# A change to a kernel

A Trainium2 kernel in raw Bass. Each change is traced through the code before it is run; then its result is given, and at the end why.

## The inputs

The reference program's inputs, by name, type and shape:

~~~text
x: float32 [8, 128, 256]
ctx_2048: float32 [8, 128, 256]
L0_attn_w_qkv: float32 [256, 768]
L0_attn_w_o: float32 [256, 256]
L0_xattn_ssm_kernel: float32 [16, 256]
L0_xattn_D: float32 [16]
L0_ffn_w_gate: float32 [1024, 256]
L0_ffn_w_up: float32 [1024, 256]
L0_ffn_w_down: float32 [256, 1024]
L0_ffn_ln_weight: float32 [1024]
L1_attn_Wx: float32 [96, 256]
L1_attn_Wdt: float32 [256, 64]
L1_attn_bdt: float32 [256]
L1_attn_A_log: float32 [256, 16]
L1_attn_D: float32 [256]
L1_xattn_ln_w: float32 [256]
L1_xattn_ln_b: float32 [256]
L1_xattn_wq: float32 [2048, 256]
L1_xattn_wq_scale: float32 []
L1_xattn_q_in_scale: float32 [256]
L1_xattn_wqx: float32 [2048, 256]
L1_xattn_wqx_scale: float32 []
L1_xattn_qx_in_scale: float32 [256]
L1_xattn_wk: float32 [1024, 256]
L1_xattn_wk_scale: float32 []
L1_xattn_k_in_scale: float32 [256]
L1_xattn_wv: float32 [1024, 256]
L1_xattn_wv_scale: float32 []
L1_xattn_v_in_scale: float32 [256]
L1_xattn_w_kv_x: float32 [2048, 256]
L1_xattn_qln_w: float32 [128]
L1_xattn_qln_b: float32 [128]
L1_xattn_kln_w: float32 [128]
L1_xattn_kln_b: float32 [128]
L1_xattn_qxln_w: float32 [128]
L1_xattn_qxln_b: float32 [128]
L1_xattn_kxln_w: float32 [128]
L1_xattn_kxln_b: float32 [128]
L1_xattn_wproj: float32 [256, 4096]
L1_xattn_proj_w_scale: float32 []
L1_xattn_proj_in_scale: float32 []
L1_xattn_proj_smooth: float32 [4096]
L1_ffn_router_w: float32 [16, 256]
L1_ffn_w_gate: float32 [16, 256, 176]
L1_ffn_w_up: float32 [16, 256, 176]
L1_ffn_w_down: float32 [16, 176, 256]
L1_ffn_sh_gate: float32 [256, 704]
L1_ffn_sh_up: float32 [256, 704]
L1_ffn_sh_down: float32 [704, 256]
L1_ffn_sh_gate_w: float32 [256, 1]
~~~

## The kernel

This version passes the check below. Parts that the changes do not touch are left out, as marked.

~~~python
import math
from contextlib import ExitStack
import concourse.bass as bass
from concourse import mybir
ALU = mybir.AluOpType
ACT = mybir.ActivationFunctionType
AX = mybir.AxisListType
F32 = mybir.dt.float32
BF16 = mybir.dt.bfloat16
U16 = mybir.dt.uint16
B, S, D = 8, 128, 256
P = 128
# ... lines 13 to 18 left out
DTR, NST = 64, 16
# ... lines 20 to 23 left out
MC = -(-FM // P)
# ... lines 25 to 32 left out
def wait(eng, sem, n):
    if n > 0:
        eng.wait_ge(sem, n)
# ... lines 36 to 45 left out
    def take(self, shape, dt=F32):
        n = math.prod(shape)
        words = n if dt == F32 else (n + 1) // 2
        ap = self.t[:, self.at:self.at + words]
        self.at += words
        if dt != F32:
            ap = ap.bitcast(dt)
        if len(shape) == 2:
            ap = ap.rearrange("p (a b) -> p a b", b=shape[1])
        if len(shape) == 3:
            ap = ap.rearrange("p (a b c) -> p a b c", b=shape[1], c=shape[2])
        return ap
# ... lines 58 to 75 left out
        self.ps = ctx.enter_context(nc.psum_tensor("ps", [P, 8, 512], F32))
# ... lines 77 to 180 left out
def attention(k):
    a, ps = k.a, k.ps
    A = Arena(k.arena)
# ... lines 184 to 306 left out
    def scalar(act, link):
        def values(b):
            act.wait_ge(qkv_psum, b + 1)
            wait(act, mixed, 2 * (b - 1))
            act.copy(v1[:, b % 2 * NH0:(b % 2 + 1) * NH0, 0:HD0],
                     ps[:, 1, 0:D].rearrange("p (h d) -> p h d", d=HD0)).then_inc(v_ready, 1)
        def turned_qk(b):
            act.wait_ge(qkT_psum, b + 1)
            wait(act, scores, 2 * b)
            act.copy(qkT.rearrange("p (e c) t -> p e (c t)", e=2), ps[:, 2:4, :]).then_inc(qkT_ready, 1)
# ... lines 317 to 320 left out
        def turned_p(b, g):
            act.wait_ge(pT_psum, 2 * b + g + 1)
            wait(act, mixed, 2 * b + g - 1)
            act.copy(pT[:, g * HH:(g + 1) * HH, :].rearrange("p (a h) t -> p a (h t)", a=2),
                     ps[:, 4 + 2 * g:6 + 2 * g, :]).then_inc(pT_ready, 1)
        def turned_mix(b, g):
            act.wait_ge(mixed, 2 * b + g + 1)
            wait(act, backed, 2 * (b - 1) + g + 1)
            act.copy(oU[:, g, :], ps[:, 4 + 2 * g, 0:2 * P]).then_inc(oU_ready, 1)
        def turned_o(b):
            act.wait_ge(oT_psum, b + 1)
            wait(act, out_psum, b)
            act.copy(oT.rearrange("p c t -> p (c t)"), ps[:, 1, D:2 * D]).then_inc(oT_ready, 1)
# ... lines 334 to 486 left out
    a, ps = k.a, k.ps
# ... lines 488 to 491 left out
    A = Arena(k.arena)
# ... lines 493 to 630 left out
def ffn(k):
    a, ps = k.a, k.ps
    A = Arena(k.arena)
# ... lines 634 to 742 left out
    def scalar(act, link):
        def front(b):
            act.wait_ge(xqT_psum, b + 1)
            wait(act, up_psum, b - 1)
            act.copy(xqT[b % 2].rearrange("p c t -> p (c t)"),
# ... lines 748 to 763 left out
        def turned(b):
            act.wait_ge(hqT_psum, b + 1)
            wait(act, down_psum, b - 1)
            act.copy(hqT[b % 2].rearrange("p c t -> p (c t)"),
# ... lines 768 to 780 left out
            if b + 2 < B:
                quantise_x(b + 2)
            if b:
                square(b - 1)
            if b in (3, 5):
                act.wait_ge(sq_done, b)
                k.proj.square(act, 12 + b // 4, k.junk)
                act.wait_ge(k.proj.squared, 13 + b // 4)
        rounded(0)
        rounded(1)
        turned(0)
        square(B - 1)
        for b in range(B):
            if b:
                turned(b)
            if b + 2 < B:
                rounded(b + 2)
    def tensor(pe):
        pe.wait_ge(k.ternary_ready, 3)
        def front(b):
            pe.wait_ge(xq_ready, b + 1)
            wait(pe, silu_ready, b - 1)
            for c in range(KC):
                last = pe.transpose(ps[:, GATE[b % 2], 0:P].bitcast(BF16)[:, c * P:(c + 1) * P],
                                    xq[b % 2][:, c * P:(c + 1) * P], k.ident_bf[:, :])
            last.then_inc(xqT_psum, 1)
        def project(b, w, bank, done):
            for n in range(2):
                for c in range(KC):
                    last = pe.matmul(ps[:, bank + n, :], xqT[b % 2][:, c, :], w[:, c, n * 512:n * 512 + 512],
                                     start=(c == 0), stop=(c == KC - 1))
            last.then_inc(done, 1)
        front(0)
        for b in range(B):
            pe.wait_ge(xqT_ready, b + 1)
            project(b, gate, GATE[b % 2], gate_psum)
            if b == 0:
                pe.wait_ge(k.x_done, 2)
            if b + 1 < B:
                front(b + 1)
            wait(pe, h_raw, b - 1)
            project(b, up, UP[b % 2], up_psum)
        def turn(b):
            pe.wait_ge(hq_ready, b + 1)
            wait(pe, hqT_ready, b - 1)
            for c in range(FC):
                last = pe.transpose(ps[:, 4 + b % 2, :].bitcast(BF16)[:, c * P:(c + 1) * P],
                                    hq[b % 2][:, c * P:(c + 1) * P], k.ident_bf[:, :])
            last.then_inc(hqT_psum, 1)
        turn(0)
        for b in range(B):
            if b + 1 < B:
                turn(b + 1)
            pe.wait_ge(hqT_ready, b + 1)
            if b < 2:
                pe.wait_ge(h_raw, B - 1)
            wait(pe, added, b - 1)
            for c in range(FC):
                last = pe.matmul(ps[:, 6 + b % 2, 0:D], hqT[b % 2][:, c, :], down[:, c, :], start=(c == 0),
                                 stop=(c == FC - 1))
            last.then_inc(down_psum, 1)
    def gpsimd(pool, link):
        def root(n, first, last):
            some = slice(first, last)
            pool.wait_ge(sq_done, last)
            link(pool.tensor_scalar(hms[:, some], ss[:, some], 1.0 / FF, 1e-6, ALU.mult, ALU.add))
            pool.tensor_tensor(hr[:, some], hms[:, some], minus_half[:, some], ALU.pow).then_inc(rms_ready, 1)
        link(pool.memset(minus_half, -0.5))
        pool.wait_ge(lnw_loaded, 16)
        for b in range(B):
            pool.wait_ge(h_raw, b + 1)
            pool.tensor_tensor(h[b], raw[b % 2], lnw, ALU.mult).then_inc(h_ready, 1)
            if b == FIRST:
                root(0, 0, FIRST)
        root(1, FIRST, B)
    return {"sync": sync, "vector": vector, "scalar": scalar, "tensor": tensor, "gpsimd": gpsimd}
def scan(k):
    a, ps = k.a, k.ps
    N = B * S
    A = Arena(k.arena)
# ... lines 861 to 867 stand in the diff
    unsplit = [A.take([k.proj.SPLIT]), k.XN[:, 0:k.proj.SPLIT // D, :].rearrange("p b d -> p (b d)")]
    A = Arena(k.arena, 15080)
    wx = A.take([KC, DTR + 2 * NST])
    bdt, dskip = A.take([KC]), A.take([KC])
    decay = A.take([KC, NST])
    one = A.take([2 * NST])
    assert A.at <= 15360, A.at
    pick = k.skip_bf[:, :]
    wdt = Arena(k.arena, 18432).take([D])
    w = k.proj
    dt_rows = state[1]
    R0, R1 = DTR, DTR + 2 * NST
    K3 = 3 * 2 * NST
    rest = state[0][R0:R1, :]
    high = state[1][R0:R1, 0:N // 2].bitcast(BF16)
    middle = state[1][R0:R1, N // 2:].bitcast(BF16)
    tmp = [read[0], read[1]]
    acc = k.XN.rearrange("p b d -> p (b d)").rearrange("p (c n) -> p c n", c=KC)
    w_loaded = k.sem("sc_w_loaded")
    low_psum = k.sem("sc_low_psum")
    low_ready = k.sem("sc_low_ready")
    dt_psum = k.sem("sc_dt_psum")
    dt_abs = k.sem("sc_dt_abs")
    dt_relu = k.sem("sc_dt_relu")
    dt_log = k.sem("sc_dt_log")
    dt_ready = k.sem("sc_dt_ready")
    acc_ready = k.sem("sc_acc_ready")
    parts_ready = k.sem("sc_parts_ready")
    pick_ready = k.sem("sc_pick_ready")
    b_psum = k.sem("sc_b_psum")
    c_psum = k.sem("sc_c_psum")
    dA_ready = k.sem("sc_dA_ready")
    dBx_ready = k.sem("sc_dBx_ready")
    state_ready = k.sem("sc_state_ready")
    c_taken = k.sem("sc_c_taken")
    read0_ready = k.sem("sc_read0_ready")
    read1_ready = k.sem("sc_read1_ready")
    summed = k.sem("sc_summed")
    out_psum = k.sem("sc_out_psum")
# ... lines 907 to 912 stand in the diff
                         (bdt, a["bdt"].rearrange("p c o -> p (c o)")),
                         (dskip, a["D1"].rearrange("p c o -> p (c o)")),
                         (decay, a["A_log"])):
            sp.dma_start(dst, src).then_inc(w_loaded, 16)
    def vector(dve, link):
        k.norm_vector(dve, link, 6, early=B - 1)
        for t in dA:
            last = dve.memset(t.rearrange("p (b s) -> p b s", s=S)[:, :, 0:1], 0.0)
        link(last)
        k.cross_constants(dve, link)
        def softplus(c):
            dve.wait_ge(dt_log, c + 1)
            dve.wait_ge(dt_relu, c + 1)
            dve.tensor_tensor(dt[:, c, :], dt[:, c, :], tmp[c], ALU.add).then_inc(dt_ready, 1)
        def scaled(c):
            dve.wait_ge(dt_ready, c + 1)
            link(dve.tensor_tensor(dtx[:, c, :], dt[:, c, :], k.XT[:, c, :], ALU.mult))
        dve.wait_ge(low_psum, 2)
        rows = banks(6)[R0:R1, :]
        link(dve.tensor_copy(high, rows))
        link(dve.tensor_tensor(rest, rows, high, ALU.subtract))
        link(dve.tensor_copy(middle, rest))
        dve.tensor_copy(parts[0:2 * NST, :], high)
        dve.tensor_copy(parts[2 * NST:4 * NST, :], middle)
        dve.tensor_tensor(parts[4 * NST:6 * NST, :], rest, middle, ALU.subtract).then_inc(parts_ready, 1)
        for c in range(KC):
            dve.wait_ge(dt_abs, c + 1)
# ... lines 940 to 954 stand in the diff
            dve.tensor_tensor_scan(state[c], dA[c], product, 0.0, ALU.mult, ALU.add).then_inc(state_ready, 1)
# ... lines 956 to 963 stand in the diff
        dve.scalar_tensor_tensor(acc[:, 0, :], k.XT[:, 0, :], dskip[:, 0:1], banks(4), ALU.mult,
                                 ALU.add).then_inc(acc_ready, 1)
        for j in range(2):
            half = slice(512 * j, 512 * j + 512)
            dve.wait_ge(summed, len(STEPS) + j)
            dve.scalar_tensor_tensor(acc[:, 1, half], k.XT[:, 1, half], dskip[:, 1:2], ps[:, 6 + j, :], ALU.mult,
                                     ALU.add).then_inc(acc_ready, 1)
        for j in range(4):
            if j == 2:
                k.norm_apply(dve, link, 7, k.X, [0])
            dve.wait_ge(out_psum, j + 1)
            last = dve.tensor_tensor(k.X[:, 2 * j:2 * j + 2, :].rearrange("p b d -> p (b d)"),
                                     k.X[:, 2 * j:2 * j + 2, :].rearrange("p b d -> p (b d)"),
                                     ps[:, j, :], ALU.add)
            if j == 0:
                link(last)
                k.norm_stats(dve, link, k.X, [0])
        link(last)
        dve.sem_inc(k.x_done, 1)
    def scalar(act, link):
        k.norm_scalar(act, 6)
        act.wait_ge(w_loaded, 80)
        link(act.activation(decay, decay, ACT.Exp))
        link(act.activation(decay, decay, ACT.Copy, scale=-1.0))
        k.turn_scalar(act, 2)
        for i in range(14, 16):
            w.square(act, i, k.junk)
        for j in range(2):
            act.wait_ge(low_psum, j + 1)
            act.copy(dt_rows[0:DTR, 512 * j:512 * j + 512], ps[0:DTR, 6 + j, :]).then_inc(low_ready, 1)
        for c in range(KC):
            act.wait_ge(dt_psum, c + 1)
            act.activation(tmp[c], banks(2 + 2 * c), ACT.Abs, bias=bdt[:, c:c + 1]).then_inc(dt_abs, 1)
            act.wait_ge(dt_abs, c + 1)
            link(act.activation(tmp[c], tmp[c], ACT.Exp, scale=-1.0))
        for c in range(KC):
            act.activation(tmp[c], tmp[c], ACT.Ln, bias=1.0).then_inc(dt_log, 1)
        for i, (n, c) in enumerate(STEPS):
            if i < 2:
                act.wait_ge(dt_ready, i + 1)
            wait(act, state_ready, i - 1)
            act.activation(dA[i % 2].rearrange("p (b s) -> p b s", s=S)[:, :, 1:],
                           dt[:, c, :].rearrange("p (b s) -> p b s", s=S)[:, :, 1:], ACT.Exp,
                           scale=decay[:, c, n:n + 1]).then_inc(dA_ready, 1)
            if i < len(w.chunks):
                w.split_scalar(act, i, unsplit[i % 2])
# ... lines 1010 to 1016 stand in the diff
        for j in range(2):
            pe.wait_ge(k.xt_ready, 10 + 2 * j)
            for c in range(KC):
                last = pe.matmul(ps[0:R1, 6 + j, :], wx[:, c, :], k.XT[:, c, 512 * j:512 * j + 512], start=(c == 0),
                                 stop=(c == KC - 1))
            last.then_inc(low_psum, 1)
        for c in range(KC):
            for j in range(2):
                if c == 0:
                    pe.wait_ge(low_ready, j + 1)
                last = pe.matmul(ps[:, 2 + 2 * c + j, :], wdt[0:DTR, c * P:(c + 1) * P],
                                 dt_rows[0:DTR, 512 * j:512 * j + 512], start=True, stop=True)
            last.then_inc(dt_psum, 1)
        def spread(n, first, bank, done):
            for j in range(2):
                last = pe.matmul(ps[:, bank + j, :], pick[0:K3, first + n:first + n + 1].broadcast_to([K3, P]), parts[0:K3, 512 * j:512 * j + 512],
                                 start=True, stop=True)
            last.then_inc(done, 1)
        def accumulate(i):
            n, c = STEPS[i]
            pe.wait_ge(read1_ready if c else read0_ready, n + 1)
            for j in range(2):
                last = pe.matmul(ps[:, 4 + 2 * c + j, :], k.ident[:, :], read[i % 2][:, 512 * j:512 * j + 512],
                                 start=(n == 0), stop=(n == NST - 1), skip_group_check=True)
                if i == len(STEPS) - 1:
                    last.then_inc(summed, 1)
            if i < len(STEPS) - 1:
# ... lines 1044 to 1061 stand in the diff
            for c in range(KC):
                last = pe.transpose(ps[:, b // 2, (b % 2) * D + c * P:(b % 2) * D + (c + 1) * P],
                                    acc[:, c, b * S:(b + 1) * S], k.ident[:, :])
            if b % 2:
                last.then_inc(out_psum, 1)
    def gpsimd(pool, link):
        M = 2 * NST
        pool.tensor_tensor(one[0:K3, :], k.ident[0:K3, 0:M], k.ident[0:K3, M:2 * M], ALU.add).then_inc(pick_ready, 1)
        pool.wait_ge(pick_ready, 1)
        pool.tensor_tensor(one[0:K3, :], one[0:K3, :], k.ident[0:K3, 2 * M:3 * M], ALU.add).then_inc(pick_ready, 1)
        pool.wait_ge(pick_ready, 2)
        pool.tensor_copy(pick[0:K3, :], one[0:K3, :]).then_inc(pick_ready, 1)
        w.total_pool(pool, link)
        for i, (n, c) in enumerate(STEPS):
            if i < len(w.chunks):
                w.split_pool(pool, i, unsplit[i % 2])
# ... lines 1078 to 1084 stand in the diff
    ORDER = ("q", "qx", "k", "v")
    COLS = {"q": NQ * HD, "qx": NQ * HD, "k": G * HD, "v": G * HD}
    SPLIT = 1024
    RANGE = 60000.0
    def __init__(self, k):
        self.k = k
        self.base, at = {}, 0
        for m in ("q", "k", "v", "qx"):
            self.base[m] = at
            at += KC * self.COLS[m]
        self.kvx_at = at
        self.ct = k.CT[:, :, :].rearrange("p c n -> p (c n)")
        self.kvx = k.wide[:, at:at + KC * 2 * G * HD].rearrange("p (c n) -> p c n", c=KC)
        self.in_scale = k.sb("in_scale", [P, KC, 4])
        self.w_scale = k.sb("w_scale", [P, 4])
        self.proj_scale = k.sb("proj_scale", [P, 2])
        self.norm2 = k.sb("norm2", [P, 24])
        self.norm2_all = k.sb("norm2_all", [P, 24])
        self.total = k.sb("total", [P, 9])
        self.ranged = k.sb("ranged", [P, 9])
        self.factor = k.sb("factor", [P, KC, 4])
        self.head_mean = k.sb("head_mean", [P, 12, G])
        self.loaded = k.sem("pw_loaded")
        self.proj_loaded = k.sem("pw_proj_loaded")
        self.squared = k.sem("pw_squared")
        self.meaned = k.sem("pw_meaned")
        self.centred = k.sem("pw_centred")
        self.summed = k.sem("pw_summed")
        self.factors_ready = k.sem("pw_factors_ready")
        self.scaled = k.sem("pw_scaled")
        self.split = k.sem("pw_split")
        self.centring = [self.raw(m, c)[:, n:n + G * HD] for m in ("q", "qx", "k") for c in range(KC)
                         for n in range(0, self.COLS[m], G * HD)]
        self.centring += [self.kvx[:, c, 0:G * HD] for c in range(KC)]
        self.chunks = [(k.wide, self.base[m] + c * self.COLS[m] + n, self.factor[:, c, j:j + 1])
                       for j, m in enumerate(self.ORDER) for c in range(KC)
                       for n in range(0, self.COLS[m], self.SPLIT)]
        self.chunks += [(k.wide, n, self.ranged[:, 4:5])
                        for n in range(self.kvx_at, self.kvx_at + KC * 2 * G * HD, self.SPLIT)]
        self.chunks += [(self.ct, n, self.ranged[:, 5:6]) for n in range(0, KC * B * S, self.SPLIT)]
        self.chunks += [(k.side, n, self.ranged[:, 6:7]) for n in range(0, 2 * NQ * D, self.SPLIT)]
    def raw(self, m, c):
        at = self.base[m] + c * self.COLS[m]
        return self.k.wide[:, at:at + self.COLS[m]]
    def parts(self, tensor, at):
        lo = at // self.SPLIT * self.SPLIT
        both = tensor[:, lo:lo + self.SPLIT].bitcast(mybir.dt.float16)
        return both[:, at - lo:self.SPLIT], both[:, self.SPLIT + at - lo:]
    def load(self, sp):
        a = self.k.a
        sp.dma_start(self.in_scale[:, :, :], a["in_scales"]).then_inc(self.loaded, 16)
        sp.dma_start(self.w_scale[:, :], a["w_scales"].broadcast_to([P, 4])).then_inc(self.loaded, 16)
        sp.dma_start(self.proj_scale[:, :], a["proj_scales"].broadcast_to([P, 2])).then_inc(self.loaded, 16)
        for m in self.ORDER:
            w = self.k.wide[:, self.base[m]:self.base[m] + KC * self.COLS[m]].rearrange("p (c n) -> p c n", c=KC)
            sp.dma_start(w, a["w" + m].rearrange("(c p) n -> p c n", p=P)).then_inc(self.loaded, 16)
        sp.dma_start(self.kvx, a["w_kv_x"].rearrange("(c p) n -> p c n", p=P)).then_inc(self.loaded, 16)
    def load_proj(self, sp):
        sp.dma_start(self.k.side[:, :].rearrange("p (c n) -> p c n", n=D),
                     self.k.a["wproj"].rearrange("(c p) n -> p c n", p=P)).then_inc(self.proj_loaded, 16)
    def square(self, act, i, junk):
        if i == 0:
            act.wait_ge(self.centred, 10)
        if i == 8:
            act.wait_ge(self.centred, len(self.centring))
            act.wait_ge(self.k.ctx_loaded, 32)
        if i == 12:
            act.wait_ge(self.proj_loaded, 16)
        wait(act, self.squared, i)
        if i < 8:
            m, c = self.ORDER[i // 2], i % 2
            n = self.COLS[m]
            act.activation(junk[:, 0:n], self.raw(m, c), ACT.Square, scale=self.in_scale[:, c, i // 2:i // 2 + 1],
                           accum_out=self.norm2[:, i:i + 1]).then_inc(self.squared, 1)
        elif i < 12:
            src = self.kvx[:, i % 2, :] if i < 10 else self.k.CT[:, i % 2, :]
            act.activation(junk[:, 0:src.shape[1]], src, ACT.Square,
                           accum_out=self.norm2[:, i:i + 1]).then_inc(self.squared, 1)
        else:
            act.activation(junk, self.k.side[:, 2048 * (i - 12):2048 * (i - 11)], ACT.Square,
# ... lines 1165 to 1176 left out
    def total_pool(self, pool, link):
# ... lines 1178 to 1180 left out
        pool.partition_all_reduce(n2[:, :], self.norm2[:, :], P,
                                  bass.bass_isa.ReduceOp.add).then_inc(self.summed, 1)
        pool.wait_ge(self.summed, 1)
# ... lines 1184 to 1199 left out
    def split_scalar(self, act, i, tmp):
# ... lines 1201 to 1205 left out
        act.mul(tmp, tensor[:, at:at + self.SPLIT], scale).then_inc(self.scaled, 1)
        act.wait_ge(self.scaled, 2 * i + 1)
        act.copy(self.parts(tensor, at)[0], tmp).then_inc(self.scaled, 1)
    def split_pool(self, pool, i, tmp):
        tensor, at, _ = self.chunks[i]
        hi, lo = self.parts(tensor, at)
        pool.wait_ge(self.scaled, 2 * i + 2)
        pool.tensor_tensor(lo, tmp, hi, ALU.subtract).then_inc(self.split, 1)
class Moe:
# ... lines 1215 to 1217 left out
    def __init__(self, k, at):
# ... lines 1219 to 1254 left out
        self.scaled = k.sem("mo_scaled")
# ... lines 1256 to 1270 left out
    def home(self, up, u):
        if not up:
            return self.k.wide, KC * P * u
        for tensor, at, u0, n in self.homes[1:]:
            if u0 <= u < u0 + n:
                return tensor, at + KC * P * (u - u0)
    def chunk(self, v):
        u = self.PAIR * (v // 2)
        tensor, at = self.home(v % 2, u)
        return tensor[:, at:at + self.words(u, self.PAIR)]
    def parts(self, up, u):
        u0 = u // self.PAIR * self.PAIR
        tensor, at = self.home(up, u0)
        n = self.words(u0, self.PAIR)
        both = tensor[:, at:at + n].bitcast(mybir.dt.float16)
# ... lines 1286 to 1339 left out
    def scale(self, dve, v):
# ... lines 1341 to 1346 left out
        dve.tensor_scalar(self.unsplit(v)[:, 0:c.shape[1]], c, self.ranged[:, v % 2:v % 2 + 1], None,
                          ALU.mult).then_inc(self.scaled, 1)
    def high_part(self, act, v):
        c = self.chunk(v)
        n = c.shape[1]
        act.wait_ge(self.scaled, v + 1)
        act.copy(c.bitcast(mybir.dt.float16)[:, 0:n], self.unsplit(v)[:, 0:n]).then_inc(self.high, 1)
# ... lines 1354 to 1356 left out
        both = c.bitcast(mybir.dt.float16)
# ... lines 1358 to 1385 left out
    def take_turned(self, act, h, r, out):
# ... lines 1387 to 1390 left out
        act.copy(self.xT, out).then_inc(self.xt_copied, 1)
        act.copy(self.xhi[h][:, :, 2 * r * S:(2 * r + 2) * S].rearrange("p c (b s) -> p c b s", b=2),
# ... lines 1393 to 1457 left out
def cross(k):
    a, ps, w, moe = k.a, k.ps, k.proj, k.moe
    NG, QH, KH = 4 * B, 8, 4
    BLK = MAXB * HD
    A = Arena(k.arena)
# ... lines 1463 to 1582 left out
    def tensor(pe):
# ... lines 1584 to 1706 left out
        blocks.spread(pe, 0)
# ... lines 1708 to 1710 left out
        blocks.spread(pe, 1)
# ... lines 1712 to 1852 left out
    def scalar(act, link):
# ... lines 1854 to 1896 left out
        def take_pT(g, t):
# ... lines 1898 to 1900 left out
            act.copy(flat(pT[t]), ps[:, 4 + t, :]).then_inc(pT_ready, 1)
# ... lines 1902 to 2001 left out
class Blocks:
    COMB_BANK, OUT_BANK = 6, 4
    def __init__(self, k):
        self.k, self.moe, self.ps = k, k.moe, k.ps
        A = Arena(k.arena, 1920)
# ... lines 2007 to 2034 left out
    def spread(self, pe, n):
        moe, (h, j), m = self.moe, self.order[n], self.rows(n)
        if j == 0:
            pe.wait_ge(moe.combT_ready, 2 * h + 2)
            pe.wait_ge(moe.pick_ready, 3)
        wait(pe, self.gated_ready, n)
        pe.matmul(self.ps[0:m, self.COMB_BANK, :], moe.pick[0:49, j * P:j * P + m], moe.combT[h][0:49], start=True,
                  stop=True).then_inc(self.comb_psum, 1)
# ... lines 2043 to 2079 left out
def experts(k):
    ps, moe, blocks = k.ps, k.moe, k.blocks
    SPARE = ps[:, 7, :]
    N = 2 * MC
    def tensor(pe):
        for n in range(N):
            if n > 2:
                blocks.project(pe, n, 0)
            if n > 1:
                blocks.spread(pe, n)
# ... lines 2090 to 2101 left out
        blocks.lower(pe, N - 1)
    def vector(dve, link):
        for n in range(N):
# ... lines 2105 to 2121 left out
    def scalar(act, link):
# ... lines 2123 to 2125 left out
        for n in range(N):
# ... lines 2127 to 2181 left out
def kernel(**inputs):
# ... lines 2183 to 2190 left out
    arrays = {
# ... lines 2192 to 2197 left out
        "pick": np.repeat(np.concatenate([np.eye(32, NST), np.eye(32, NST), np.eye(NST)]).astype(f32), P, axis=1),
# ... lines 2199 to 2240 left out
~~~

## The check

Each version is built for the chip and then run in the instruction-level simulator with its race detector on. The run must end, and the outputs must be finite and agree with the reference within bounds. A version can fail by a data race, a semaphore race, a deadlock, NaN or inf, wrong values, a read of memory that it has not written, or a refusal by the build. The simulator fills memory that was never written with NaN and refuses most reads of bytes that still belong to an earlier tile.

## Change 1, to the kernel above

~~~diff
--- before.py
+++ after.py
@@ -861,7 +861,7 @@
     dt = A.take([KC, N])
     dtx = A.take([KC, N])
     dA = [A.take([N]) for _ in range(2)]
-    dBx, c_copy = A.take([N]), A.take([N])
+    c_copy = A.take([N])
     state = [A.take([N]) for _ in range(2)]
     read = [A.take([N]) for _ in range(2)]
     parts = A.take([N], BF16)
@@ -907,6 +907,8 @@
     STEPS = [(n, c) for n in range(NST) for c in range(KC)]
     def banks(i):
         return ps[:, i:i + 2, :].rearrange("p a b -> p (a b)")
+    def home(n, c):
+        return 2 * ((n + c) % 2)
     def sync(sp):
         sp.wait_ge(k.x_done, 2)
         for dst, src in ((wx, a["Wx"].rearrange("(c p) n -> p c n", p=P)), (wdt[0:DTR], a["Wdt"]),
@@ -940,15 +942,13 @@
             dve.tensor_scalar(dt[:, c, :], banks(2 + 2 * c), bdt[:, c:c + 1], 0.0, ALU.add,
                               ALU.max).then_inc(dt_relu, 1)
         softplus(0)
+        softplus(1)
         scaled(0)
+        scaled(1)
         for i, (n, c) in enumerate(STEPS):
-            if i == 1:
-                softplus(1)
-                scaled(1)
-            dve.wait_ge(b_psum, n + 1)
-            wait(dve, state_ready, i - 1)
-            product = banks(0) if c else dBx
-            dve.tensor_tensor(product, dtx[:, c, :], banks(0), ALU.mult).then_inc(dBx_ready, 1)
+            product = banks(home(n, c))
+            dve.wait_ge(b_psum, i + 1)
+            dve.tensor_tensor(product, dtx[:, c, :], product, ALU.mult).then_inc(dBx_ready, 1)
             dve.wait_ge(dBx_ready, i + 1)
             dve.wait_ge(dA_ready, i + 1)
             wait(dve, read1_ready if c else read0_ready, n)
@@ -956,8 +956,8 @@
             if c:
                 dve.wait_ge(state_ready, i + 1)
                 dve.wait_ge(c_taken, n + 1)
-                wait(dve, summed, i - 1)
-                dve.tensor_tensor(read[1], state[1], banks(2), ALU.mult).then_inc(read1_ready, 1)
+                wait(dve, summed, 2 * n - 1)
+                dve.tensor_tensor(read[1], state[1], banks(home(n, 0)), ALU.mult).then_inc(read1_ready, 1)
         dve.wait_ge(k.xt_psum, 12)
         dve.wait_ge(w.split, len(w.chunks))
         dve.wait_ge(summed, len(STEPS) - 1)
@@ -1010,7 +1010,7 @@
             if c:
                 act.wait_ge(c_psum, n + 1)
                 wait(act, read0_ready, n)
-                act.copy(c_copy, banks(2)).then_inc(c_taken, 1)
+                act.copy(c_copy, banks(home(n, 0))).then_inc(c_taken, 1)
     def tensor(pe):
         k.turn_tensor(pe, 3, 2)
         pe.wait_ge(w_loaded, 80)
@@ -1044,18 +1044,24 @@
                 last.then_inc(summed, 1)
         pe.wait_ge(pick_ready, 3)
         pe.wait_ge(parts_ready, 1)
-        spread(0, 0, 0, b_psum)
+        spread(0, 0, home(0, 0), b_psum)
         pe.wait_ge(dt_relu, 2)
-        spread(0, NST, 2, c_psum)
+        spread(0, 0, home(0, 1), b_psum)
         for n in range(NST):
+            if n:
+                accumulate(2 * n - 1)
+            pe.wait_ge(state_ready, 2 * n + 1)
+            spread(n, NST, home(n, 0), c_psum)
+            if n:
+                accumulate(2 * n - 2)
             if n + 1 < NST:
                 pe.wait_ge(state_ready, 2 * n + 2)
-                spread(n + 1, 0, 0, b_psum)
+                spread(n + 1, 0, home(n + 1, 0), b_psum)
                 pe.wait_ge(read1_ready, n + 1)
                 pe.wait_ge(c_taken, n + 1)
-                spread(n + 1, NST, 2, c_psum)
-            accumulate(2 * n)
-            accumulate(2 * n + 1)
+                spread(n + 1, 0, home(n + 1, 1), b_psum)
+        accumulate(len(STEPS) - 2)
+        accumulate(len(STEPS) - 1)
         for b in range(B):
             if b in (0, 4):
                 pe.wait_ge(acc_ready, 2 + b // 4)
@@ -1078,7 +1084,7 @@
             if c == 0:
                 pool.wait_ge(c_taken, n + 1)
                 pool.wait_ge(state_ready, i + 1)
-                wait(pool, summed, i - 1)
+                wait(pool, summed, 2 * n)
                 pool.tensor_tensor(read[0], state[0], c_copy, ALU.mult).then_inc(read0_ready, 1)
     return {"sync": sync, "vector": vector, "scalar": scalar, "tensor": tensor, "gpsimd": gpsimd}
 class Projections:
~~~

### Trace

1. Hunks in diff order.
 - Arena: `dBx` goes, so `c_copy`, `state`, `read`, `parts` and the first `unsplit` move down 1024 words.
 - `home(n, c)`: new local, returns PSUM pair 0 or 2.
 - Vector: `softplus(1)` and `scaled(1)` precede the loop; the product is formed in place in `banks(home(n, c))`; `b_psum` is waited at i + 1; `wait(dve, state_ready, i - 1)` goes; `read[1]` waits `summed` 2n - 1 and reads `banks(home(n, 0))`.
 - Scalar: `c_copy` reads `banks(home(n, 0))`.
 - Tensor: one B spread per step, one C spread per n, accumulates reordered.
 - Pool: `read[0]` waits `summed` at 2n.

2. Arena. With `Arena(k.arena)` taken as starting at word 0, the words are: `dt` 0-2048, `dtx` to 4096, `dA` to 6144, `c_copy` to 7168, `state` to 9216, `read` to 11264, `parts` to 11776, `unsplit` to 12800. The old end was 13824, and the separate arena at 15080 does not move. Do the moved buffers meet earlier users? `high`, `rest` and `dt_rows` are written only after `low_psum`, whose matmul needs `xt_ready` and follows the earlier Tensor work; `tmp` is written after `dt_psum`, and `unsplit` in the step loop. The prefetch lines of other phases are left out; the printed lines show no new overlap. `dBx` has no remaining use.

3. Bank schedule. n even gives `home(n,0)` = 0 and `home(n,1)` = 2; n odd gives 2 and 0. Thus `home(n+1,0)` equals `home(n,1)`, and `home(n+1,1)` equals `home(n,0)`. `b_psum` counts: B(0,0) makes 1, B(0,1) makes 2, B(1,0) makes 3, B(1,1) makes 4. The loop emits B(n+1,0) before B(n+1,1), so the count is i + 1 for step i, matching `dve.wait_ge(b_psum, i + 1)`.

4. First trips on Tensor. B(0,0) goes to banks 0-1. After `pe.wait_ge(dt_relu, 2)`, B(0,1) goes to banks 2-3, whose dt values were read by ScalarE (`dt_abs`, which Vector waits for) and then by Vector (`dt_relu`). That read is closed.
 At n = 0 the engine waits `state_ready` 1 and spreads C(0) into 0-1: scan 0 has finished with that product. It waits `state_ready` 2 and spreads B(1,0) into 2-3: scan 1 is done. It waits `read1_ready` 1 and `c_taken` 1 and spreads B(1,1) into 0-1: both C readers are done.
 At n = 1: accumulate(1), `state_ready` 3, C(1) into 2-3, accumulate(0), `state_ready` 4, B(2,0) into 0-1, then `read1_ready` 2 and `c_taken` 2, B(2,1) into 2-3.

5. Can two engines meet in one bank? The Trainium skill's PSUM page makes any two engines on one bank and quadrant an error, reads included. C(n) in `home(n,0)` is read by ScalarE after `c_psum` n + 1 and by Vector only after `c_taken` n + 1, so the two reads are ordered. While ScalarE copies it, Vector works on step (n,1) in the other pair. When Tensor writes B(n+1,0), Vector may be reading C(n) in the opposite pair. When it writes B(n+1,1), Vector may be forming product (n+1,0), again in the opposite pair. No meeting is found.

6. The new product operands: `dtx` is in SBUF, the second input and the output are the same fp32 PSUM words. There is one PSUM tensor input and a 4-byte output, which the PSUM page allows. The scan takes `dA` from SBUF and the product from PSUM. The read-after-write is held by `dve.wait_ge(dBx_ready, i + 1)`.

7. Does the removed `state_ready` wait expose a product still being scanned? The old `dBx` needed scan i - 2 to be over. Now each pair is refilled by Tensor before Vector writes it. For c = 0 the refill waited `state_ready` 2n; for c = 1 it waited `read1_ready` n and `c_taken` n. Each wait reaches Vector through `b_psum`. `state[c]` stays guarded by `wait(dve, read1_ready if c else read0_ready, n)`, and `dA` by ScalarE's own `wait(act, state_ready, i - 1)`.

8. `summed` in the new order 1, 0, 3, 2, ..., 29, 28, 30, 31. accumulate(2m+1) for m up to 14 makes 2m + 1; accumulate(2m) for m up to 14 makes 2m + 2; accumulate(30) makes 31; accumulate(31) makes 32 and 33.
 Vector overwrites `read[1]` at n after 2n - 1, which is accumulate(2n-1). Pool overwrites `read[0]` at n after 2n, which is accumulate(2n-2). At n = 1: 1 and 2. At n = 8: 15 is accumulate(15), 16 is accumulate(14). At n = 15: 29 is accumulate(29), 30 is accumulate(28). All exact.
 The tail waits 31 before `banks(4)`, which is accumulate(30), the last c = 0 sum; then 32 and 33 for banks 6 and 7. All increments come from Tensor, whose matmuls complete in program order by the skill's TensorE page.

9. Accumulation groups. accumulate(1) starts banks 6-7 and accumulate(0) starts banks 4-5, each with `start=(n == 0)`. Within a pair n still ascends to 15. Spreads touch pairs 0 and 2 only, with `start=True`, so they clear no bits of the running sums and overwrite Vector's products.

10. Is there a cycle? In iteration n Tensor first needs `read1_ready` n, met because it was already waited in iteration n - 1. `state_ready` 2n + 1 needs B(n,0), already emitted, and `read0_ready` n. That read0(n-1) needs `c_taken` n and `summed` 2n - 2, which is accumulate(2n-4), issued in iteration n - 1.
 After C(n), accumulate(2n-2) needs the same `read0_ready` n. Then `state_ready` 2n + 2 needs B(n,1), emitted earlier. `read1_ready` n + 1 needs `c_taken` n + 1 and `summed` 2n - 1, which is issued at the top of iteration n. `c_taken` n + 1 needs `read0_ready` n and `c_psum` n + 1. Every edge points backwards.
 At n = 15, accumulate(29), C(15) and accumulate(28) run first; then read0(15) sees 30, read1(15) sees 29, and the two closing accumulates proceed.

11. Split work between ScalarE and Pool. Pool at i = 2n waits `c_taken` n + 1, made by ScalarE at i = 2n + 1 after `split_scalar(2n+1)`. The waits at the head of `split_scalar` are left out, but that interleaving is untouched. Pool's changed wait, `summed` 2n, is met before accumulate(2n) is reached.

12. Early `softplus(1)`: it needs `dt_log` 2 and `dt_relu` 2. ScalarE issues both logs before its step loop, with no dependence on `dt_ready`; both relus precede on Vector. `scaled(1)` waits `dt_ready` 2. Those increments come from one engine in order, so ScalarE's waits for 1 and 2 are unambiguous. `tmp[1]` is `read[1]`, overwritten only after that wait.

13. End of phase. Transposes rewrite banks 0-3 after `acc_ready`. The last users are scan 31 in pair 0, and C(15) in pair 2, read by ScalarE and by the final `read[1]` product. Accumulate(31) waited `read1_ready` 16, and Vector waited `c_taken` 16 first, so both are closed.

14. Weighing. The riskiest access is B(n+1,1) overwriting C(n) in `home(n,0)`; it is closed by `pe.wait_ge(read1_ready, n + 1)` with `pe.wait_ge(c_taken, n + 1)`. The reordered `summed` counts match their consumers at first, middle and last trips. No fault is found; remaining doubt is the omitted arena users of other phases. The forecast is a pass.

Verdict before the run: it passes the check (chance of passing: 88 in 100).

### Result

The version passed the check. It also gave the right result on a Trainium2 chip.

## Why change 1 passed

A near version failed with a data race:

~~~text
PsumBankConflict: PSUM bank conflict (core 0): DVE READ(ps) and the earlier Activation READ(ps) both use PSUM bank 0, partitions 0-31, and nothing orders them: the earlier instruction is Activation instruction #195 and engine DVE is only synchronized with Activation instructions through #192.
Prior Instruction I-3806 : ACT TensorCopy wait:S[sc_c_psum]>=1 out=[dt.float32@arena_set+6144:[[18688, 128], [1, 1024]]] in=[dt.float32@ps_set:[[4096, 128], [1, 1024]]]  update:S[sc_c_taken]++1
[cut]
~~~

From that version to this one:

~~~diff
--- before.py
+++ after.py
@@ -956,5 +956,5 @@
             if c:
                 dve.wait_ge(state_ready, i + 1)
-                dve.wait_ge(c_psum, n + 1)
+                dve.wait_ge(c_taken, n + 1)
                 wait(dve, summed, 2 * n - 1)
                 dve.tensor_tensor(read[1], state[1], banks(home(n, 0)), ALU.mult).then_inc(read1_ready, 1)
~~~

The change puts C(n) in the same pair that held product (n, 0), and two engines read it there: ScalarE in `act.copy(c_copy, banks(home(n, 0)))` and Vector in the `read[1]` product. Both are reads, but the Trainium skill's PSUM page counts reads against reads: two engines on one bank and quadrant at once raise a collision. Data order alone is therefore not enough.

The line that keeps them apart is `dve.wait_ge(c_taken, n + 1)`, since `c_taken` is incremented by that copy when it completes.

The near version had `dve.wait_ge(c_psum, n + 1)` there. That proves the C matmuls are done, but not the copy. Its message names the pair: a DVE read of `ps` against the earlier Activation read on bank 0, the Activation instruction being the one that waits `sc_c_psum` >= 1 and updates `sc_c_taken`. At n = 0, `home(0, 0)` is 0, which fits. DVE was synchronized with Activation only through #192, and the copy is #195.

Tensor's own `pe.wait_ge(read1_ready, n + 1)` and `pe.wait_ge(c_taken, n + 1)`, the same in both versions, free the pair for B(n+1, 1). The passing version also gave the right result on a chip; no chip run of the near version is shown.

The trace in hindsight. Step 5 decided it: it applied the reads-included bank rule and closed the two C reads with `c_taken` n + 1, the wait the near version lacks. Recounted: `summed` reaches 2n - 1 at accumulate(2n-1) and 2n at accumulate(2n-2), for n from 1 to 15; the old arena end 13824 less 1024 is 12800. Step 14 ranked the later overwrite by B(n+1,1) as riskiest, while the near version broke at the paired reads. Step 2's assumed arena start and unseen users of other phases, and step 11's unseen `split_scalar` head, rested on left-out lines; the pass settles them for the simulator run.

To carry over. When a change moves a PSUM operand that two engines read, check that the second reader waits for the first reader's completion and not merely for the producer, since reads of one bank by two engines also conflict.
